# A change to a kernel

A Trainium2 kernel in raw Bass. Each change is traced through the code before it is run; then its result is given, and at the end why.

## The inputs

From the reference program:

~~~python
kernel_name = 'mk_perceiver_d2_seqx_r4_fcc7f2'
~~~

The reference program's inputs, by name, type and shape:

~~~text
x: float32 [32, 64, 256]
ctx_1024: float32 [32, 256, 256]
itok_BxS_0_511: int32 [32, 64]
fside_SxS2_0: float32 [64, 256]
L0_xattn_w_kv_comp: float32 [256, 64]
L0_xattn_w_q_down: float32 [256, 96]
L0_xattn_w_q_up: float32 [96, 1024]
L0_xattn_w_q_rope: float32 [96, 1024]
L0_xattn_w_k_up: float32 [64, 1024]
L0_xattn_w_k_rope: float32 [64, 64]
L0_xattn_w_v_up: float32 [64, 1024]
L0_xattn_w_out: float32 [1024, 256]
L0_attn_W_in: float32 [1024, 256]
L0_attn_conv_w: float32 [512, 4]
L0_attn_conv_b: float32 [512]
L0_attn_W_x: float32 [96, 512]
L0_attn_W_dt: float32 [512, 64]
L0_attn_b_dt: float32 [512]
L0_attn_A_log: float32 [512, 16]
L0_attn_Dp: float32 [512]
L0_attn_W_out: float32 [256, 512]
L0_ffn_gate_w: float32 [64, 256]
L0_ffn_gate_b: float32 [64]
L0_ffn_w1: float32 [64, 176, 256]
L0_ffn_w2: float32 [64, 256, 176]
L0_ffn_w3: float32 [64, 176, 256]
L0_ffn_ws1: float32 [352, 256]
L0_ffn_ws2: float32 [256, 352]
L0_ffn_ws3: float32 [352, 256]
L1_xattn_Wq: float32 [16, 256, 16]
L1_xattn_bq: float32 [16, 16]
L1_xattn_Wk: float32 [16, 256, 16]
L1_xattn_bk: float32 [16, 16]
L1_xattn_Wv: float32 [16, 256, 16]
L1_xattn_bv: float32 [16, 16]
L1_xattn_Wo: float32 [256, 256]
L1_xattn_bo: float32 [256]
L1_attn_Wq: float32 [256, 256]
L1_attn_Wk: float32 [256, 256]
L1_attn_Wv: float32 [256, 256]
L1_attn_Wo: float32 [256, 256]
L1_ffn_w_router: float32 [256, 64]
L1_ffn_b_router: float32 [64]
L1_ffn_we_gate: float32 [64, 256, 128]
L1_ffn_we_up: float32 [64, 256, 128]
L1_ffn_we_down: float32 [64, 128, 256]
L1_ffn_ws_gate: float32 [256, 128]
L1_ffn_ws_up: float32 [256, 128]
L1_ffn_ws_down: float32 [128, 256]
~~~

## The kernel

This version passes the check below. Parts that the changes do not touch are left out, as marked.

~~~python
from contextlib import ExitStack
import numpy as np
import concourse.bass as bass
from concourse import mybir
F32 = mybir.dt.float32
I32 = mybir.dt.int32
U32 = mybir.dt.uint32
ALU = mybir.AluOpType
ACT = mybir.ActivationFunctionType
AX_X = mybir.AxisListType.X
P = 128
B, S, D = 32, 64, 256
SK = 256
T = B * S
NT = T // P
KD = D // P
H = 16
# ... lines 18 to 22 left out
DI, NST, DTR, KC = 512, 16, 64, 4
# ... lines 24 to 26 left out
E = 64
CAP0, K0, I0, SI0 = 128, 6, 176, 352
K1, F1, NGR, TOPG, RSCALE = 8, 128, 8, 4, 2.5
# ... lines 30 to 35 left out
HK = 16
class Stage:
    def __init__(self, nc, name):
        self.nc, self.name, self.ctx, self.sems = nc, name, ExitStack(), {}
    def sb(self, name, shape, dt=F32):
        return self.ctx.enter_context(self.nc.sbuf_tensor(f"{self.name}_{name}", shape, dt))
    def ps(self, name, shape):
        return self.ctx.enter_context(self.nc.psum_tensor(f"{self.name}_{name}", shape, F32))
    def sem(self, name, u=0):
        if (name, u) not in self.sems:
            self.sems[name, u] = self.nc.alloc_semaphore(f"{self.name}_{name}{u}")
        return self.sems[name, u]
def bc(ap, shape):
    return ap.broadcast_to(shape)
class LayerNorm:
# ... lines 51 to 58 left out
    def vector_stats(self, v):
# ... lines 60 to 75 left out
        v.reciprocal(self.rstd[:, :], self.tmp[:, 1, :]).then_inc(st.sem("ln_rstd"), 1)
# ... lines 77 to 81 left out
    def vector_tile(self, v, p, u):
        st, X, t = self.st, self.e["X"], 2 * p + u
        v.wait_ge(st.sem("xs_free", u), p)
        v.tensor_scalar(self.xs[:, u, :], X[:, t, :], self.mean[:, bass.ds(t, 1)],
                        self.rstd[:, bass.ds(t, 1)], ALU.subtract, ALU.mult).then_inc(st.sem("xs_ready", u), 1)
# ... lines 87 to 111 left out
    def step(p, j, begun=lag + 1, over=0):
        for i in order or range(lag + 1):
            a = j + lag - i
            if parts[i] and over <= i < begun:
                parts[i](p + a // R, a % R)
    for j in range(-lag, 0):
        step(0, j, begun=lag + j + 1)
# ... lines 119 to 126 left out
def stage_mla(nc, e, d):
    st = Stage(nc, "a")
    sb, ps, sem = st.sb, st.ps, st.sem
# ... lines 130 to 132 left out
    with st.ctx:
# ... lines 134 to 162 left out
        sc = sb("sc", [P, 2, H, 4])
# ... lines 164 to 166 left out
        seen = sb("seen", [P, NT, LOOK])
# ... lines 168 to 180 left out
        with nc.Block() as block:
            @block.sync
            def _(sp):
                for dst, src in LOADS:
                    sp.dma_start(dst, src).then_inc(sem("weights"), 16)
# ... lines 186 to 229 left out
            def _(a):
# ... lines 231 to 245 left out
                def mean(p, u):
# ... lines 247 to 251 left out
                    a.dma_start(mean_v[bass.ds(2 * p + u, 1), :], mrow[:, u, :, :].rearrange("p b c -> p (b c)")).then_inc(sem("mean_stored", u), 16)
# ... lines 253 to 264 left out
            def _(v):
# ... lines 266 to 281 left out
                v.tensor_tensor(idx[:, :, :], idx[:, :, :], bc(rows[:, 0, None, :], [P, LOOK, NT]), ALU.add).then_inc(sem("seg"), 1)
# ... lines 283 to 304 left out
        with nc.Block() as block:
            @block.gpsimd
            def _(g):
# ... lines 308 to 315 left out
                def products(p, u):
# ... lines 317 to 319 left out
                    g.tensor_tensor(prod2[:, :, :], q[:, u], bc(kg[:, u, 2:3, :], [P, H, W2]), ALU.mult).then_inc(sem("prod2", u), 1)
                def weighted(p, u):
                    g.wait_ge(sem("probs", u), p + 1)
                    g.wait_ge(sem("ol_free", u), p)
                    for j in range(LOOK):
                        g.tensor_tensor(ol[:, u, j], bc(sc[:, u, :, j:j + 1], [P, H, KVC]),
                                        bc(kg[:, u, j:j + 1, 0:KVC], [P, H, KVC]), ALU.mult).then_inc(sem("ol", u), 1)
# ... lines 327 to 360 left out
            def _(a):
# ... lines 362 to 370 left out
                def exps(p, u):
                    a.wait_ge(sem("shifted", u), p + 1)
                    a.activation(sc[:, u, :, 0:LOOK], sc[:, u, :, 0:LOOK], ACT.Exp).then_inc(sem("exp", u), 1)
# ... lines 374 to 379 left out
            def _(v):
                def front(p, u):
                    v.wait_ge(sem("kg", u), 48 * p)
                    v.tensor_copy(idxt[:, u, 0:LOOK], idx[:, :, bass.ds(2 * p + u, 1)].rearrange("p j o -> p (j o)")).then_inc(sem("idxt", u), 1)
                    ln.vector_tile(v, p, u)
                def scores(p, u):
# ... lines 386 to 388 left out
                    v.tensor_tensor(kra[:, u, 0], kk, bc(cosq[:, None, :], [P, LOOK, RD]), ALU.mult).then_inc(sem("kra", u), 1)
                    v.tensor_tensor(kra[:, u, 1, :, 0:hf], kk[:, :, hf:RD], bc(sinq[:, None, 0:hf], [P, LOOK, hf]), ALU.mult).then_inc(sem("kra", u), 1)
                    v.tensor_tensor(kra[:, u, 1, :, hf:RD], kk[:, :, 0:hf], bc(sinq[:, None, hf:RD], [P, LOOK, hf]), ALU.mult).then_inc(sem("kra", u), 1)
# ... lines 392 to 395 left out
                    for j in range(LOOK - 1):
                        v.tensor_tensor(prod[:, :, :], q[:, u], bc(kg[:, u, j:j + 1, :], [P, H, W2]), ALU.mult).then_inc(sem("prod"), 1)
                        v.wait_ge(sem("prod"), 2 * t + j + 1)
                        v.tensor_reduce(sc[:, u, :, j], prod[:, :, :], AX_X, ALU.add).then_inc(sem("sdot", u), 1)
                        v.wait_ge(sem("sdot", u), 2 * p + j + 1)
                    v.wait_ge(sem("prod2", u), p + 1)
                    v.tensor_reduce(sc[:, u, :, 2], prod2[:, :, :], AX_X, ALU.add).then_inc(sem("prod2_used", u), 1)
# ... lines 403 to 407 left out
                    v.tensor_reduce(mx[:, u, 0, :], s3, AX_X, ALU.max).then_inc(sem("smax", u), 1)
                    v.wait_ge(sem("smax", u), p + 1)
                    v.tensor_tensor(s3, s3, bc(mx[:, u, 0, :, None], [P, H, LOOK]), ALU.subtract).then_inc(sem("shifted", u), 1)
                    v.wait_ge(sem("exp", u), p + 1)
                    v.tensor_reduce(mx[:, u, 1, :], s3, AX_X, ALU.add).then_inc(sem("ssum", u), 1)
                    v.wait_ge(sem("ssum", u), p + 1)
                    v.reciprocal(mx[:, u, 2, :], mx[:, u, 1, :]).then_inc(sem("srec", u), 1)
                    v.wait_ge(sem("srec", u), p + 1)
                    v.tensor_tensor(s3, s3, bc(mx[:, u, 2, :, None], [P, H, LOOK]), ALU.mult).then_inc(sem("probs", u), 1)
# ... lines 417 to 428 left out
def stage_mamba(nc, e, d):
    st = Stage(nc, "b")
    sb, ps, sem = st.sb, st.ps, st.sem
    X, ident = e["X"], e["ident"]
    NB, CQ = GT // S, 2
# ... lines 434 to 437 left out
    with st.ctx:
# ... lines 439 to 486 left out
        with nc.Block() as block:
            @block.sync
            def _(sp):
                for dst, src in LOADS:
                    sp.dma_start(dst, src).then_inc(sem("weights"), 16)
                def load(g, nq, first=False):
# ... lines 493 to 497 left out
                    for k in range(2):
                        src = rows[bass.ds(g, 1), k * NST + CQ * nq:k * NST + CQ * nq + CQ, :].rearrange("o n t -> (o n t)")
                        sp.dma_start(bcb[:, nq % 2, k].rearrange("p n t -> p (n t)"), src.partition_broadcast(P)).then_inc(sem("bcast", nq % 2), 16)
# ... lines 501 to 536 left out
                def step(g, i):
                    s, c, nq = i % HB, i % NCH, i // NCH
                    if nq == 0:
                        pe.wait_ge(sem("y", c), g)
                    pe.wait_ge(sem("hc", s), PG * g + i // HB + 1)
                    for j in range(CQ):
                        mm = pe.matmul(psy[:, c, :], ident[:, :], h[:, s, j, :], start=(nq == 0 and j == 0),
                                       stop=(nq == NQ - 1 and j == CQ - 1))
                    mm.then_inc(sem("h_free", s), 1)
                    if i == NQ * NCH - 1:
                        pe.wait_ge(sem("yz"), NCH * (g + 1))
                        for t in range(GT // P):
                            out = [pso, ln.psT][t % 2]
                            pe.wait_ge(sem("x_added", t % 2), 2 * g + t // 2)
                            for cc in range(NCH):
                                mm = pe.matmul(out[:, 0:D], yz[:, cc, t * P:(t + 1) * P], wout[:, cc, :], start=(cc == 0), stop=(cc == NCH - 1))
                            mm.then_inc(sem("out", t % 2), 1)
                interleave(pe, piece, step, TENSOR_AT)
            @block.scalar
            def _(a):
# ... lines 557 to 563 left out
                def piece(g, r):
# ... lines 565 to 580 left out
                    elif r == 9:
# ... lines 582 to 586 left out
                        a.dma_start(rows[bass.ds(g, 1)].rearrange("o n t -> (o n) t"), dbc[DTR:DTR + 2 * NST, :]).then_inc(sem("rows_stored"), 16)
                    elif 10 <= r < 14:
# ... lines 589 to 592 left out
                        src = psw[:, (9 + c) % 2, :]
                        carry_waits(a, sem("passed_act"))
                        a.activation(buf(delta, g)[:, c, :], src, ACT.Relu, bias=bdt[:, c:c + 1])
                        a.activation(th[:, c, :], src, ACT.Abs, bias=bdt[:, c:c + 1]).then_inc(sem("psw_free", (9 + c) % 2), 1)
# ... lines 597 to 602 left out
                def step(g, i):
                    s, c, nq = i % DB, i % NCH, i // NCH
                    if i == 0:
                        a.wait_ge(sem("delta"), g + 1)
                        a.wait_ge(sem("A_neg"), 1)
                    a.wait_ge(sem("scan", s), PD * g + i // DB)
                    carry_waits(a, sem("passed_act"))
                    dv = buf(delta, g)[:, c, :].rearrange("p (b l) -> p b l", b=NB)[:, :, 1:S]
                    for j in range(CQ):
                        n = CQ * nq + j
                        ins = a.activation(dA[:, s, j, :].rearrange("p (b l) -> p b l", b=NB)[:, :, 1:S], dv, ACT.Exp,
                                           scale=A[:, c, n:n + 1])
                    ins.then_inc(sem("dA", s), 1)
# ... lines 616 to 618 left out
            def _(g_):
# ... lines 620 to 630 left out
                def step(g, i):
                    s, c, nq = i % HB, i % NCH, i // NCH
                    g_.wait_ge(sem("h_free", s), PG * g + i // HB)
                    if c == 0:
                        g_.wait_ge(sem("bcast", nq % 2), 32 * (NQ // 2 * g + nq // 2 + 1))
                    carry_waits(g_, sem("passed_pool"))
                    g_.tensor_tensor(h[:, s], bc(buf(dx, g)[:, c:c + 1, :], [P, CQ, GT]), bcb[:, nq % 2, 0], ALU.mult).then_inc(sem("bx", s), 1)
                interleave(g_, piece, step, POOL_AT)
            @block.vector
            def _(v):
# ... lines 641 to 648 left out
                def piece(g, r):
                    if r < NCH:
                        wait_bank(v, "psw_free", g, r, 1)
                        acc = buf(xz, g)[:, r, :].rearrange("p (b l) -> p b l", b=NB)
                        v.tensor_scalar(acc, xcp[:, r, :, 0:S], convw[:, r, 0:1], convb[:, r:r + 1], ALU.mult, ALU.add).then_inc(sem("cv", r), 1)
# ... lines 654 to 657 left out
                def step(g, i):
                    s, q, c, nq = i % HB, i % DB, i % NCH, i // NCH
                    k = PG * g + i // HB
                    v.wait_ge(sem("dA", q), PD * g + i // DB + 1)
                    v.wait_ge(sem("bx", s), k + 1)
                    hs = h[:, s].rearrange("p j n -> p (j n)")
                    v.tensor_tensor_scan(hs, dA[:, q].rearrange("p j n -> p (j n)"), hs, 0.0, ALU.mult, ALU.add).then_inc(sem("scan", q), 1)
                    v.wait_ge(sem("scan", q), PD * g + i // DB + 1)
                    v.tensor_tensor(h[:, s], h[:, s], bcb[:, nq % 2, 1], ALU.mult).then_inc(sem("hc", s), 1)
                    if nq == NQ - 1:
                        v.wait_ge(sem("h_free", s), k + 1)
                        if c < 2:
                            v.wait_ge(sem("out", c), 2 * g)
                        v.scalar_tensor_tensor(yz[:, c, :], buf(xz, g)[:, c, :], Dp[:, c:c + 1], psy[:, c, :], ALU.mult, ALU.add).then_inc(sem("y", c), 1)
                        v.wait_ge(sem("y", c), g + 1)
                        v.tensor_tensor(yz[:, c, :], yz[:, c, :], buf(xz, g)[:, NCH + c, :], ALU.mult).then_inc(sem("yz"), 1)
                    if i == NQ * NCH - 1:
                        for t in range(GT // P):
                            out = [pso, ln.psT][t % 2]
                            v.wait_ge(sem("out", t % 2), 2 * g + t // 2 + 1)
                            xt = X[:, bass.ds(4 * g + t, 1), :].rearrange("p o d -> p (o d)")
                            v.tensor_tensor(xt, xt, out[:, 0:D], ALU.add).then_inc(sem("x_added", t % 2), 1)
                interleave(v, piece, step, VECTOR_AT)
def stage_moe(nc, e, d, layer):
    st = Stage(nc, f"m{layer}")
    sb, ps, sem = st.sb, st.ps, st.sem
    X, ident = e["X"], e["ident"]
    capped = layer == 0
    K = K0 if capped else K1
    NB_ = E if capped else NB1
# ... lines 688 to 692 left out
    R = 4
    with st.ctx:
        xnT = sb("xnT", [P, KD, T])
        gslot = sb("gslot", [P, NT, K], U32)
        wts = sb("wts", [P, NT, K])
# ... lines 698 to 700 left out
        with r.ctx:
# ... lines 702 to 707 left out
            sc, sel = r.sb("sc", [P, NT, E]), r.sb("sel", [P, NT, E])
            ex = r.sb("ex", [P, NT, E])
            row = r.sb("row", [P, 4, NT])
            top, topi, topf = r.sb("top", [P, NT, 8]), r.sb("topi", [P, NT, 8], U32), r.sb("topf", [P, NT, 8])
            oh, pr = r.sb("oh", [P, NT, K, E]), r.sb("pr", [P, NT, K, E])
            mask = r.sb("mask", [P, NT, E])
            before = r.sb("before", [P, NT + 1, E])
# ... lines 715 to 731 left out
            with nc.Block() as block:
                @block.sync
                def _(sp):
                    for dst, src in LOADS:
                        sp.dma_start(dst, src).then_inc(rs("weights"), 16)
# ... lines 737 to 774 left out
                def _(a):
                    ln.scalar_std(a)
                    with a.Fori(0, NT // 2) as p:
                        for u in range(2):
# ... lines 779 to 784 left out
                            a.activation(sc[:, bass.ds(t, 1), :].rearrange("p o e -> p (o e)"), psc[:, 8 * u, :], ACT.Copy).then_inc(rs("logits_out", u), 1)
                    if capped:
                        a.wait_ge(rs("shifted"), 1)
                        a.activation(ex[:, :, :], sc[:, :, :], ACT.Exp).then_inc(rs("exp"), 1)
                    else:
                        for u in range(2):
                            a.wait_ge(rs("logits_out", u), NT // 2)
                        a.activation(ex[:, :, :], sc[:, :, :], ACT.Exp, scale=-1.0).then_inc(rs("exp"), 1)
                @block.gpsimd
                def _(g):
# ... lines 795 to 798 left out
                    with g.Fori(0, NT // 2) as p:
                        for u in range(2):
                            t = 2 * p + u
                            g.wait_ge(rs("scattered", u), 16 * K * p)
                            carry_waits(g, rs("passed_pool"))
                            g.tensor_copy(ids[:, u, :], sloti[:, bass.ds(t, 1), :].rearrange("p o k -> p (o k)")).then_inc(rs("ids"), 1)
                            g.tensor_copy(idt[:, u:u + 1], tokid[:, bass.ds(t, 1)]).then_inc(rs("ids"), 1)
# ... lines 806 to 811 left out
                    for u in range(2):
                        g.wait_ge(rs("scattered", u), 16 * K * (NT // 2))
                @block.vector
                def _(v):
                    v.wait_ge(rs("weights"), W_ALL)
                    n_step = [0]
                    def step(ins):
                        n_step[0] += 1
                        ins.then_inc(rs("chain"), 1)
                        v.wait_ge(rs("chain"), n_step[0])
# ... lines 822 to 830 left out
                    if capped:
                        step(v.tensor_reduce(row[:, 0, :], sc[:, :, :], AX_X, ALU.max))
                        v.tensor_tensor(sc[:, :, :], sc[:, :, :], bc(row[:, 0, :, None], NE), ALU.subtract).then_inc(rs("shifted"), 1)
# ... lines 834 to 838 left out
                    else:
# ... lines 840 to 842 left out
                        step(v.tensor_tensor(sel[:, :, :], sc[:, :, :], bc(gb[:, None, :], NE), ALU.add))
                        for t in range(NT):
                            for k in range(NGR):
                                ins = v.max(gt8[:, t, k, :], sel[:, t, 8 * k:8 * k + 8])
                        step(ins)
                        step(v.tensor_tensor(gs[:, :, :], gt8[:, :, :, 0], gt8[:, :, :, 1], ALU.add))
                        for t in range(NT):
                            ins = v.max(top[:, t, :], gs[:, t, :])
                        step(ins)
                        for t in range(NT):
                            ins = v.max_index(topi[:, t, :], top[:, t, :], gs[:, t, :])
                        step(ins)
                        step(v.tensor_copy(topf[:, :, 0:TOPG], topi[:, :, 0:TOPG]))
                        g4 = pr[:, :, 0:TOPG, 0:NGR]
                        step(v.tensor_tensor(pr[:, :, 0, 0:NGR], bc(iota[:, None, 0:NGR], [P, NT, NGR]), bc(topf[:, :, 0:1], [P, NT, NGR]), ALU.is_equal))
                        for k in range(1, TOPG):
                            step(v.tensor_tensor(pr[:, :, k, 0:NGR], bc(iota[:, None, 0:NGR], [P, NT, NGR]), bc(topf[:, :, k:k + 1], [P, NT, NGR]), ALU.is_equal))
                        step(v.tensor_reduce(gm[:, :, :], g4.rearrange("p t k g -> p t g k"), AX_X, ALU.add))
                        step(v.tensor_tensor(sel[:, :, :].rearrange("p t (g k) -> p t g k", k=8), sel[:, :, :].rearrange("p t (g k) -> p t g k", k=8),
                                             bc(gm[:, :, :, None], [P, NT, NGR, 8]), ALU.mult))
                    for t in range(NT):
                        ins = v.max(top[:, t, :], sel[:, t, :])
                    step(ins)
                    for t in range(NT):
                        ins = v.max_index(topi[:, t, :], top[:, t, :], sel[:, t, :])
                    step(ins)
                    step(v.tensor_copy(topf[:, :, :], topi[:, :, :]))
                    for k in range(K):
# ... lines 871 to 886 stand in the diff
                        step(v.tensor_tensor(before[:, t + 1, :], before[:, t, :], pst[:, t, :], ALU.add))
                    step(v.tensor_tensor(sel[:, :, :], before[:, 0:NT, :], psl[:, :, :], ALU.add))
                    if capped:
                        step(v.tensor_scalar(ex[:, :, :], sel[:, :, :], float(CAP0), DROPPED, ALU.is_ge, ALU.mult))
                        step(v.tensor_tensor(sel[:, :, :], sel[:, :, :], ex[:, :, :], ALU.add))
                        step(v.tensor_tensor(sel[:, :, :], sel[:, :, :], bc(base[:, None, :], NE), ALU.add))
                    else:
# ... lines 894 to 900 left out
                        step(v.tensor_tensor(sel[:, :, :], sel[:, :, :], bc(nb[:, 3:4, :], NE), ALU.add))
                        for n in range(2):
                            step(v.tensor_scalar(ex[:, n, :], nb[:, 2, :], iotab[:, n:n + 1], None, ALU.is_le))
                        step(v.tensor_reduce(ebc[:, :], ex[:, 0:2, :], AX_X, ALU.add))
                        v.tensor_scalar(ebc[:, :], ebc[:, :], float(E - 1), None, ALU.min).then_inc(rs("ebc"), 1)
                        v.wait_ge(rs("ebt"), 1)
                        step(v.tensor_copy(ebrow[:, :], psc[0:1, 0:4, :].rearrange("p a b -> p (a b)")[:, 0:NB_]))
                    for k in range(K):
                        ins = v.tensor_tensor(pr[:, :, k, :], oh[:, :, k, :], sel[:, :, :], ALU.mult)
# ... lines 910 to 915 stand in the diff
                        step(v.tensor_scalar(slotf[:, :, :], slotf[:, :, :], float(SLOTS0 - 1), None, ALU.min))
                    step(v.tensor_copy(gslot[:, :, :], slotf[:, :, :]))
        x = Stage(nc, f"m{layer}x")
        xs = x.sem
        with x.ctx:
# ... lines 921 to 929 left out
            psx = [x.ps(f"psx{u}", [P, 512]) for u in range(2)]
            psh = [x.ps(f"psh{u}", [P, 2, NBW, P] if capped else [P, 4, NBW, P]) for u in range(2)]
            psyy = [x.ps(f"psy{u}", [P, 512]) for u in range(2)]
            NR = NB_ // R
            def used(p, j):
                return (R // 2) * p + j // 2
            with nc.Block() as block:
                @block.sync
                def _(sp):
                    sp.dma_start(tabi[:, :, :], slot_tok.rearrange("(n r p) o -> r n (p o)", p=P, r=TR)).then_inc(xs("table"), 16)
                    def weights(p, j):
                        b = R * p + j
                        if not capped:
                            b = sp.value_load(ebrow[0:1, bass.ds(b, 1)], min_val=0, max_val=E - 1)
                        sp.dma_start(w13[:, j].rearrange("p k g n i -> p (k g n i)"), d[f"m{layer}_w13"][bass.ds(b, 1)].rearrange("o p n -> (o p) n")).then_inc(xs("w", j), 16)
                        sp.dma_start(w2[:, j].rearrange("p n d -> p (n d)"), d[f"m{layer}_w2"][bass.ds(b, 1)].rearrange("o p n -> (o p) n")).then_inc(xs("w", j), 16)
# ... lines 946 to 952 left out
                def _(g):
                    g.wait_ge(xs("tok"), NTR)
                    with g.Fori(0, NR) as p:
                        for j in range(R):
# ... lines 957 to 959 left out
                            g.tensor_copy(tokb[:, j, :], tok[:, bass.ds(R * p + j, 1)]).then_inc(xs("tokb", j), 1)
# ... lines 961 to 997 left out
                def _(a):
# ... lines 999 to 1008 left out
                    def store(p, j):
                        u = j % 2
                        a.wait_ge(xs("yb", u), used(p, j) + 1)
                        a.dma_start(y.rearrange("(b p) d -> b p d", p=P)[bass.ds(R * p + j, 1)].rearrange("o p d -> (o p) d"), yb[:, j, :]).then_inc(xs("y_stored", j), 16)
                    in_steps(a, [rows, gate, store], NR, R)
                    for j in range(R):
                        a.wait_ge(xs("y_stored", j), 16 * NR)
# ... lines 1016 to 1035 left out
        with c.ctx:
# ... lines 1037 to 1043 left out
            with nc.Block() as block:
# ... lines 1045 to 1049 left out
                def _(g):
                    with g.Fori(0, NT // 2) as p:
                        for u in range(2):
                            g.wait_ge(cs("yg", u), 16 * K * p)
                            g.wait_ge(cs("yg_used", u), p)
                            carry_waits(g, cs("passed_pool"))
                            g.tensor_copy(gi[:, u, :], gslot[:, bass.ds(2 * p + u, 1), :].rearrange("p o k -> p (o k)")).then_inc(cs("gi", u), 1)
# ... lines 1057 to 1092 left out
                def _(v):
                    with v.Fori(0, NG) as g:
# ... lines 1095 to 1103 left out
                        for t in range(4):
# ... lines 1105 to 1110 left out
                            v.wait_ge(cs("yg", u), 16 * K * (k_ + 1))
                            carry_waits(v, cs("passed_dve"))
                            for k in range(K):
                                ins = v.scalar_tensor_tensor(xt, yg[:, u, k, :], wts[:, bass.ds(4 * g + t, 1), k:k + 1].rearrange("p o k -> p (o k)"),
                                                             xt, ALU.mult, ALU.add)
                                if k < K - 1:
                                    ins.then_inc(cs("acc", u), 1)
                                    v.wait_ge(cs("acc", u), (K - 1) * k_ + k + 1)
                                    carry_waits(v, cs("passed_dve"))
                            ins.then_inc(cs("yg_used", u), 1)
# ... lines 1121 to 1124 left out
def stage_cross(nc, e, d):
    st = Stage(nc, "x")
    sb, ps, sem = st.sb, st.ps, st.sem
    X, ident = e["X"], e["ident"]
    F2, HP, NR = 2, H // 2, 4
    ISC = float(HK) ** -0.5
    with st.ctx:
        wq, wk, wv, wo = (sb(n, [P, KD, D]) for n in ("wq", "wk", "wv", "wo"))
        bq, bk, bv = (sb(n, [P, F2]) for n in ("bq", "bk", "bv"))
        bo, one = sb("bo", [1, D]), sb("one", [1, P])
        maskr, bm = sb("maskr", [P, SK]), sb("bm", [P, 2])
# ... lines 1136 to 1142 left out
        pT = sb("pT", [P, 2, HP, 2, P])
# ... lines 1144 to 1150 left out
        with q.ctx:
            ln = LayerNorm(q, e)
            pq = [q.ps(f"pq{n}", [P, GT]) for n in range(2)]
            with nc.Block() as block:
                @block.sync
                def _(sp):
                    for dst, src in LOADS:
                        sp.dma_start(dst, src).then_inc(qs("weights"), 16)
# ... lines 1159 to 1174 left out
                def _(a):
# ... lines 1176 to 1180 left out
                    with a.Fori(0, NG) as g:
                        for f in range(F2):
                            a.wait_ge(qs("q_done", f), g + 1)
                            carry_waits(a, qs("passed_act"))
                            a.activation(qT[:, f, bass.ds(GT * g, GT)], pq[f][:, :], ACT.Identity, bias=bq[:, f:f + 1]).then_inc(qs("q_out", f), 1)
# ... lines 1186 to 1194 left out
        psO = ps("psO", [P, 512])
# ... lines 1196 to 1205 left out
        with nc.Block() as block:
# ... lines 1207 to 1215 left out
            def _(g):
                with g.Fori(0, NT) as p:
                    for u in range(2):
                        g.wait_ge(sem("s_done", u), p)
                        carry_waits(g, sem("passed_pool"))
                        for f in range(F2):
                            ins = g.tensor_tensor(qblk[:, u, f], bc(qT[:, f, bass.ds(P * p + S * u, S)].rearrange("p (o n) -> p o n", o=1), [P, 2, S]),
                                                  bc(bm[:, :, None], [P, 2, S]), ALU.mult)
                        ins.then_inc(sem("qblk", u), 1)
            @block.tensor
            def _(pe):
# ... lines 1227 to 1249 left out
                def turn(p, u, h):
                    b = 2 * p + u
                    for n in range(2):
                        pe.wait_ge(sem("pT", n), 2 * b + h)
                        for i in range(4):
                            hp, t = 4 * h + 2 * n + i // 2, i % 2
# ... lines 1256 to 1273 left out
                def step(p, u, joined, ahead):
                    b = 2 * p + u
                    pe.wait_ge(sem("exp", u), p + 1)
                    turn(p, u, 0)
                    if joined:
                        turn_oc(p - 1)
                    if ahead:
                        keys(p + 1, u)
                    turn(p, u, 1)
                    if joined:
                        project(p - 1)
                    if ahead:
                        scores(p + 1, u)
                    for n in range(2):
                        pe.wait_ge(sem("pT", n), 2 * b + 2)
                    pe.wait_ge(sem("v_out"), b + 1)
                    pe.wait_ge(sem("oc"), b)
                    if joined:
                        pe.wait_ge(sem("x_added"), p)
                    for hp in range(HP):
                        r, f = hp // 2, hp % 2
                        for t in range(2):
                            mm = pe.matmul(psO[:, hp * 32:hp * 32 + 32], pT[:, u, hp, t, :], val[:, u, t, f * P + 32 * r:f * P + 32 * r + 32],
                                           start=(t == 0), stop=(t == 1))
                    mm.then_inc(sem("o_done", u), 1)
                    if ahead:
                        values(p + 1, u)
# ... lines 1301 to 1305 left out
            def _(a):
                def keys(p, u):
                    a.wait_ge(sem("s_done", u), p)
                    a.wait_ge(sem("k_done"), 2 * p + u + 1)
                    for f in range(F2):
                        ins = a.activation(kT[:, u, f, :], psK[:, f, :], ACT.Identity, bias=bk[:, f:f + 1])
                    ins.then_inc(sem("k_out"), 1)
# ... lines 1313 to 1316 left out
                def exps(p, u):
                    a.wait_ge(sem("nm", u), p + 1)
                    a.wait_ge(sem("rsum", u), p)
                    for hp in range(HP):
                        ins = a.activation(s[:, u, hp, :], s[:, u, hp, :], ACT.Exp, bias=nm[:, u, hp:hp + 1], scale=ISC,
                                           accum_out=sm[:, u, hp:hp + 1])
                    ins.then_inc(sem("exp", u), 1)
                def turned(p, u, h):
                    a.wait_ge(sem("p_turned", 1), 2 * (2 * p + u) + h + 1)
                    a.activation(pT[:, u, 4 * h + 2:4 * h + 4].rearrange("p h t n -> p (h t n)"), psP[1][:, :], ACT.Copy).then_inc(sem("pT", 1), 1)
                def finish(p):
                    a.wait_ge(sem("y_done"), p)
                    a.wait_ge(sem("oc_turned"), p + 1)
                    for f in range(F2):
                        ins = a.activation(oT[:, f, :], psO[:, f * P:(f + 1) * P], ACT.Identity, bias=bv[:, f:f + 1])
                    ins.then_inc(sem("oT"), 1)
# ... lines 1333 to 1337 left out
                def step(p, u, joined, ahead):
                    turned(p, u, 0)
                    if joined:
                        finish(p - 1)
                    if ahead:
                        keys(p + 1, u)
                    turned(p, u, 1)
                    if u == 0:
                        exps(p, 1)
                    elif ahead:
                        exps(p + 1, 0)
                    if ahead:
                        values(p + 1, u)
                schedule(a, start, step, finish)
            @block.vector
            def _(v):
                def scores(p, u, ahead):
# ... lines 1355 to 1359 left out
                    for hp in range(HP):
                        r, f = hp // 2, hp % 2
                        ins = v.tensor_tensor_reduce(s[:, u, hp, :], psS[:, r, f, :], maskr[:, :], 1.0, -3.0e38, ALU.add, ALU.max,
                                                     mx[:, u, hp:hp + 1])
                    ins.then_inc(sem("masked"), 1)
                    v.wait_ge(sem("masked"), b + 1)
                    v.tensor_scalar(nm[:, u, :], mx[:, u, :], -ISC, None, ALU.mult).then_inc(sem("nm", u), 1)
                def turned(p, u, h):
                    v.wait_ge(sem("p_turned", 0), 2 * (2 * p + u) + h + 1)
                    v.tensor_copy(pT[:, u, 4 * h:4 * h + 2].rearrange("p h t n -> p (h t n)"), psP[0][:, :]).then_inc(sem("pT", 0), 1)
# ... lines 1370 to 1372 left out
                def step(p, u, joined, ahead):
                    turned(p, u, 0)
                    turned(p, u, 1)
                    if joined:
                        finish(p - 1)
                    if ahead:
                        scores(p + 1, u, True)
                    v.wait_ge(sem("exp", u), p + 1)
                    v.reciprocal(rs_[:, u, :], sm[:, u, :]).then_inc(sem("rsum", u), 1)
                    v.wait_ge(sem("rsum", u), p + 1)
                    v.wait_ge(sem("oc_turned"), p)
                    v.wait_ge(sem("o_done", u), p + 1)
                    for h2 in range(2):
                        lo = S * h2
                        src = psO[lo:lo + S, 0:HP * 32].rearrange("p (r f c) -> p r f c", r=NR, f=F2)[:, :, :, HK * h2:HK * h2 + HK]
                        w = bc(rs_[lo:lo + S, u, :].rearrange("p (r f) -> p r f", f=F2)[:, :, :, None], [S, NR, F2, HK])
                        out = oc[S * u:S * u + S, :].rearrange("p (f r c) -> p r f c", f=F2, r=NR)[:, :, :, HK * h2:HK * h2 + HK]
                        ins = v.tensor_tensor(out, src, w, ALU.mult)
                    ins.then_inc(sem("oc"), 1)
                def finish(p):
                    v.wait_ge(sem("y_done"), p + 1)
                    carry_waits(v, sem("passed_dve"))
                    xt = X[:, bass.ds(p, 1), :].rearrange("p o d -> p (o d)")
                    v.tensor_tensor(xt, xt, psO[:, 0:D], ALU.add).then_inc(sem("x_added"), 1)
                schedule(v, start, step, finish)
def stage_self(nc, e, d):
    st = Stage(nc, "s")
    sb, ps, sem = st.sb, st.ps, st.sem
    X, ident = e["X"], e["ident"]
    F2, HP, NR = 2, H // 2, 4
    ISC = float(HK) ** -0.5
    with st.ctx:
        wq, wqs, wk, wks, wv, wo = (sb(n, [P, KD, D]) for n in ("wq", "wqs", "wk", "wks", "wv", "wo"))
        cos, sin = sb("cos", [P, S]), sb("sin", [P, S])
        causal, bm = sb("causal", [P, S]), sb("bm", [P, 2])
        xnT = sb("xnT", [P, KD, T])
        qT, kT = sb("qT", [P, F2, T]), sb("kT", [P, F2, T])
        vall = sb("vall", [P, NT, D])
        q = Stage(nc, "sq")
        qs = q.sem
        with q.ctx:
            ln = LayerNorm(q, e)
            xts = q.sb("xts", [P, 2, KD, P])
            ra = q.sb("ra", [P, 2, 2, GT])
            psv = q.ps("psv", [P, 512])
            pr = [[q.ps(f"pr{n}{m}", [P, GT]) for m in range(2)] for n in range(2)]
            LOADS = [(wq[:, :, :], d["s_wq"]), (wqs[:, :, :], d["s_wqs"]), (wk[:, :, :], d["s_wk"]), (wks[:, :, :], d["s_wks"]),
                     (wv[:, :, :], d["s_wv"]), (wo[:, :, :], d["s_wo"]), (cos[:, :], d["s_cos"]), (sin[:, :], d["s_sin"]),
                     (causal[:, :], d["s_causal"]), (bm[:, :], d["pair_mask"])]
            W_ALL = 16 * len(LOADS)
            UNITS = [(w, ws, out, f) for w, ws, out in ((wq, wqs, qT), (wk, wks, kT)) for f in range(F2)]
            with nc.Block() as block:
                @block.sync
                def _(sp):
                    for dst, src in LOADS:
                        sp.dma_start(dst, src).then_inc(qs("weights"), 16)
                    sp.wait_ge(qs("weights"), W_ALL)
                @block.tensor
                def _(pe):
# ... lines 1432 to 1440 left out
                    with pe.Fori(0, NG) as g:
                        for i, (w, ws, _, f) in enumerate(UNITS):
                            n = i % 2
                            pe.wait_ge(qs("turned", n), 4 * g + 2 * (i // 2))
                            for m, ww in enumerate((w, ws)):
                                for k in range(KD):
                                    mm = pe.matmul(pr[n][m][:, :], ww[:, k, f * P:(f + 1) * P], xnT[:, k, bass.ds(GT * g, GT)], start=(k == 0), stop=(k == KD - 1))
                            mm.then_inc(qs("qk", n), 1)
                @block.scalar
                def _(a):
                    ln.scalar_std(a)
                    with a.Fori(0, NT // 2) as p:
                        for u in range(2):
                            t = 2 * p + u
                            a.wait_ge(qs("v_done", u), p)
                            ln.scalar_tile(a, p, u, xnT[:, :, bass.ds(P * t, P)])
# ... lines 1457 to 1459 left out
                            a.activation(vall[:, bass.ds(t, 1), :].rearrange("p o d -> p (o d)"), psv[:, 0:D], ACT.Copy).then_inc(qs("v_out", u), 1)
                @block.vector
                def _(v):
# ... lines 1463 to 1467 left out
                    with v.Fori(0, NG) as g:
                        for i, (_, _, out, f) in enumerate(UNITS):
                            n = i % 2
                            v.wait_ge(qs("qk", n), 2 * g + i // 2 + 1)
                            shape = [P, GT // S, S]
                            for m, tab in enumerate((cos, sin)):
                                v.tensor_tensor(ra[:, n, m, :].rearrange("p (b s) -> p b s", s=S), pr[n][m][:, :].rearrange("p (b s) -> p b s", s=S),
                                                bc(tab[:, None, :], shape), ALU.mult).then_inc(qs("turned", n), 1)
# ... lines 1476 to 1482 stand in the diff
        pT = sb("pT", [P, 2, HP, P])
# ... lines 1484 to 1490 stand in the diff
            step(0, 0, False, True)
            step(0, 1, True, True)
            with eng.Fori(1, NP2 - 1) as p:
                step(p, 0, True, True)
                step(p, 1, True, True)
# ... lines 1496 to 1500 left out
        with nc.Block() as block:
            @block.gpsimd
            def _(g):
                def queries(p, u):
                    t = 2 * p + u
                    g.wait_ge(sem("s_done", u), p)
                    carry_waits(g, sem("passed_pool"))
                    for f in range(F2):
                        for b in range(2):
                            g.tensor_tensor(qblk[:, u, f, b], bc(qT[:, f, bass.ds(P * t + S * b, S)].rearrange("p (o n) -> p o n", o=1), [P, 2, S]),
# ... lines 1511 to 1522 stand in the diff
                    pass
                schedule(g, start, step, finish)
            @block.tensor
            def _(pe):
                def scores(p, u):
                    pe.wait_ge(sem("ready", u), p + 1)
                    pe.wait_ge(sem("masked", 1 - u), p + u)
                    for f in range(F2):
                        for b in range(2):
                            for r in range(NR):
                                o = (2 * f + b) * S
                                mm = pe.matmul(psS[:, r, o:o + S], qblk[32 * r:32 * r + 32, u, f, b].rearrange("p a n -> p (a n)"),
                                               kb[32 * r:32 * r + 32, u, f, S * b:S * b + S], start=True, stop=True)
                    mm.then_inc(sem("s_done", u), 1)
                def turn_oc(p, u, last=False):
                    pe.wait_ge(sem("oc"), 2 * p + u + 1)
                    if not last:
                        pe.wait_ge(sem("pT", 0), 2 * p + u + 2)
                    for f in range(F2):
                        mm = pe.transpose(psP[:, 0, f * P:(f + 1) * P], oc[:, f * P:(f + 1) * P], ident[:, :])
                    mm.then_inc(sem("oc_turned"), 1)
                def project(p, u, last=False):
                    pe.wait_ge(sem("oT"), 2 * p + u + 1)
                    if not last:
                        pe.wait_ge(sem("pT", 1), 2 * p + u + 2)
                    for f in range(F2):
                        mm = pe.matmul(psP[:, 1, 0:D], oT[:, f, :], wo[:, f, :], start=(f == 0), stop=(f == F2 - 1))
# ... lines 1550 to 1553 left out
                def step(p, u, joined, ahead):
                    t = 2 * p + u
                    pe.wait_ge(sem("exp", u), p + 1)
                    if joined:
                        pe.wait_ge(sem("oT"), t - 1)
                        pe.wait_ge(sem("x_added"), t - 1)
                    for h in range(2):
                        pe.wait_ge(sem("pT", h), t)
                        for i in range(4):
                            hp = 4 * h + i
                            mm = pe.transpose(psP[:, h, i * P:(i + 1) * P], s[:, u, hp // 2, hp % 2].rearrange("p b k -> p (b k)"), ident[:, :])
                        mm.then_inc(sem("p_turned", h), 1)
                    if joined:
                        turn_oc(*before(p, u))
                    if ahead:
                        scores(p + 1, u)
                    if joined:
                        project(*before(p, u))
                    for h in range(2):
                        pe.wait_ge(sem("pT", h), t + 1)
                    pe.wait_ge(sem("v_ready", u), p + 1)
# ... lines 1575 to 1583 stand in the diff
                    project(p, u, True)
                schedule(pe, start, step, finish)
            @block.scalar
            def _(a):
                def exps(p, u):
                    a.wait_ge(sem("shifted", u), p + 1)
# ... lines 1590 to 1592 left out
                def step(p, u, joined, ahead):
                    a.wait_ge(sem("p_turned", 0), 2 * p + u + 1)
                    a.activation(pT[:, u, 0:4].rearrange("p h n -> p (h n)"), psP[:, 0, :], ACT.Copy).then_inc(sem("pT", 0), 1)
                    if joined:
                        finish(*before(p, u))
                    if u == 0:
                        exps(p, 1)
                    elif ahead:
                        exps(p + 1, 0)
# ... lines 1602 to 1608 left out
            def _(v):
                def shifted(p, u, ahead):
# ... lines 1611 to 1616 left out
                    v.tensor_tensor(sv, psS[:, :, 0:4 * S].rearrange("p r (o k) -> p r o k", k=S), bc(causal[:, None, None, :], [P, NR, 4, S]),
                                    ALU.add).then_inc(sem("masked", u), 1)
                    v.wait_ge(sem("masked", u), p + 1)
                    v.tensor_reduce(mx[:, u, 0, :], flat, AX_X, ALU.max).then_inc(sem("max", u), 1)
                    v.wait_ge(sem("max", u), p + 1)
                    v.tensor_tensor(flat, flat, bc(mx[:, u, 0, :, None], [P, 4 * NR, S]), ALU.subtract).then_inc(sem("shifted", u), 1)
# ... lines 1623 to 1625 left out
                def step(p, u, joined, ahead):
                    t = 2 * p + u
                    v.wait_ge(sem("exp", u), p + 1)
                    v.tensor_reduce(mx[:, u, 1, :], s[:, u].rearrange("p r f b k -> p (r f b) k"), AX_X, ALU.add).then_inc(sem("sum", u), 1)
                    v.wait_ge(sem("p_turned", 1), t + 1)
                    v.tensor_copy(pT[:, u, 4:8].rearrange("p h n -> p (h n)"), psP[:, 1, :]).then_inc(sem("pT", 1), 1)
                    v.wait_ge(sem("sum", u), p + 1)
                    v.reciprocal(mx[:, u, 2, :], mx[:, u, 1, :]).then_inc(sem("rsum", u), 1)
                    v.wait_ge(sem("rsum", u), p + 1)
                    if joined:
                        finish(*before(p, u))
                    if ahead:
                        shifted(p + 1, u, True)
                    v.wait_ge(sem("oc_turned"), t)
                    v.wait_ge(sem("o_done", u), p + 1)
# ... lines 1641 to 1647 stand in the diff
                    ins.then_inc(sem("oc"), 1)
                def finish(p, u):
                    t = 2 * p + u
                    v.wait_ge(sem("y_done"), t + 1)
                    carry_waits(v, sem("passed_dve"))
                    xt = X[:, bass.ds(t, 1), :].rearrange("p o d -> p (o d)")
                    v.tensor_tensor(xt, xt, psP[:, 1, 0:D], ALU.add).then_inc(sem("x_added"), 1)
                schedule(v, start, step, finish)
def build(nc, d, out, stages):
    ctx = ExitStack()
    with ctx:
        X = ctx.enter_context(nc.sbuf_tensor("X", [P, NT, D], F32))
# ... lines 1660 to 1683 left out
def layout(i):
# ... lines 1685 to 1718 left out
    f["iota_e"] = np.arange(E, dtype=np.float32)
    f["slot_base"] = np.arange(E, dtype=np.float32) * CAP0
    f["iota_b"] = c(np.arange(2 * P, dtype=np.float32).reshape(2, P).T)
    f["tokid"] = c(np.arange(T, dtype=np.int32).reshape(NT, P).T)
    f["ltri"] = np.triu(np.ones((P, P), np.float32), 1)
    f["ones"] = np.ones((P, P), np.float32)
# ... lines 1725 to 1728 left out
    f["m0_w13"] = c(np.stack([w1, w3], 1).transpose(0, 5, 4, 1, 2, 3).reshape(E, P, -1))
    f["m0_w2"] = c(i["L0_ffn_w2"].reshape(E, D, 2, IH).transpose(0, 3, 2, 1).reshape(E, IH, -1))
    w1, w3 = (i[f"L0_ffn_{n}"].reshape(SB0, IH, KD, P) for n in ("ws1", "ws3"))
    f["m0_ws13"] = c(np.stack([w1, w3], 0).transpose(4, 3, 0, 1, 2))
# ... lines 1733 to 1735 left out
    f["m1_w13"] = c(np.stack([w1, w3], 1).transpose(0, 3, 2, 1, 4).reshape(E, P, -1))
    f["m1_w2"] = c(i["L1_ffn_we_down"])
    w1, w3 = (i[f"L1_ffn_{n}"].reshape(KD, P, F1) for n in ("ws_gate", "ws_up"))
    f["m1_ws13"] = c(np.stack([w1, w3], 0).transpose(2, 1, 0, 3).reshape(P, KD, 2, 1, F1))
    f["m1_ws2"] = c(i["L1_ffn_ws_down"].reshape(F1, 1, D))
    for n in "qkv":
        f[f"x_w{n}"] = c(by_row(i[f"L1_xattn_W{n}"].transpose(1, 0, 2).reshape(D, D)))
        f[f"x_b{n}"] = c(i[f"L1_xattn_b{n}"].reshape(2, P).T)
    f["x_wo"] = c(by_row(i["L1_xattn_Wo"].T))
    f["x_bo"] = c(i["L1_xattn_bo"].reshape(1, D))
    f["x_mask"] = c(i["fside_SxS2_0"])
    f["pair_mask"] = (np.arange(P)[:, None] // HK % 2 == np.arange(2)).astype(np.float32)
    swap = np.arange(D).reshape(H, 2, HK // 2)[:, ::-1].reshape(D)
    for n in "qk":
        w = i[f"L1_attn_W{n}"]
        f[f"s_w{n}"], f[f"s_w{n}s"] = c(by_row(w.T)), c(by_row(w[swap].T))
    f["s_wv"], f["s_wo"] = c(by_row(i["L1_attn_Wv"].T)), c(by_row(i["L1_attn_Wo"].T))
    cs, sn = rope_tables(np.arange(S), HK)
    f["s_cos"], f["s_sin"] = c(np.tile(cs.T, (P // HK, 1))), c(np.tile(sn.T, (P // HK, 1)))
    f["s_causal"] = np.where(np.arange(S)[None, :] > np.arange(P)[:, None] % S, NEG, 0.0).astype(np.float32)
# ... lines 1756 to 1760 left out
def kernel(**inputs):
# ... lines 1762 to 1764 left out
    arrays = layout({k: np.asarray(v) for k, v in inputs.items()})
# ... lines 1766 to 1772 left out
    return r.results[0]["out_x"].reshape(B, S, D)
~~~

## The check

Each version is built for the chip and then run in the instruction-level simulator with its race detector on. The run must end, and the outputs must be finite and agree with the reference within bounds. A version can fail by a data race, a semaphore race, a deadlock, NaN or inf, wrong values, a read of memory that it has not written, or a refusal by the build. The simulator fills memory that was never written with NaN and refuses most reads of bytes that still belong to an earlier tile. The race detector takes semaphore waits and drains, with what follows from them, as order. Queue order serves between TensorE's matmuls and transposes, except in the row-tile case below; on another engine it does not order a compute instruction's write after an earlier compute instruction's read, whatever the distance. It also counts as data races, when nothing orders them, two engines on one PSUM bank and 32-partition quadrant, reads included; two matmuls from different row tiles of one tiling mode into one bank and quadrant; and two Pool instructions in which different Q7 cores both read or both write the same 16 partitions, the cores being counted from each operand's start partition. A wait on an engine's compute instruction covers its earlier compute instructions. Most reads of SBUF or PSUM bytes last written under another tensor's name are refused, padding included.

## Change 1, to the kernel above

~~~diff
--- before.py
+++ after.py
@@ -871,16 +871,6 @@
                         ins = v.tensor_tensor(oh[:, :, k, :], bc(iota[:, None, :], NE), bc(topf[:, :, k:k + 1], NE), ALU.is_equal)
                     step(ins)
                     v.tensor_reduce(mask[:, :, :], oh[:, :, :, :].rearrange("p t k e -> p t e k"), AX_X, ALU.add).then_inc(rs("mask"), 1)
-                    for k in range(K):
-                        ins = v.tensor_tensor(pr[:, :, k, :], oh[:, :, k, :], sc[:, :, :], ALU.mult)
-                    step(ins)
-                    step(v.tensor_reduce(wts[:, :, :], pr[:, :, :, :], AX_X, ALU.add))
-                    if not capped:
-                        step(v.tensor_reduce(row[:, 0, :], wts[:, :, :], AX_X, ALU.add))
-                        step(v.tensor_scalar(row[:, 0, :], row[:, 0, :], 1e-20, None, ALU.add))
-                        step(v.reciprocal(row[:, 1, :], row[:, 0, :]))
-                        step(v.tensor_scalar(wts[:, :, :], wts[:, :, :], RSCALE, None, ALU.mult))
-                        step(v.tensor_tensor(wts[:, :, :], wts[:, :, :], bc(row[:, 1, :, None], [P, NT, K]), ALU.mult))
                     v.wait_ge(rs("ranks"), 1)
                     step(v.memset(before[:, 0, :], 0.0))
                     for t in range(NT):
@@ -910,6 +900,16 @@
                     step(ins)
                     step(v.tensor_reduce(slotf[:, :, :], pr[:, :, :, :], AX_X, ALU.add))
                     v.tensor_copy(sloti[:, :, :], slotf[:, :, :]).then_inc(rs("sloti"), 1)
+                    for k in range(K):
+                        ins = v.tensor_tensor(pr[:, :, k, :], oh[:, :, k, :], sc[:, :, :], ALU.mult)
+                    step(ins)
+                    step(v.tensor_reduce(wts[:, :, :], pr[:, :, :, :], AX_X, ALU.add))
+                    if not capped:
+                        step(v.tensor_reduce(row[:, 0, :], wts[:, :, :], AX_X, ALU.add))
+                        step(v.tensor_scalar(row[:, 0, :], row[:, 0, :], 1e-20, None, ALU.add))
+                        step(v.reciprocal(row[:, 1, :], row[:, 0, :]))
+                        step(v.tensor_scalar(wts[:, :, :], wts[:, :, :], RSCALE, None, ALU.mult))
+                        step(v.tensor_tensor(wts[:, :, :], wts[:, :, :], bc(row[:, 1, :, None], [P, NT, K]), ALU.mult))
                     if capped:
                         step(v.tensor_scalar(top[:, :, 0:K], slotf[:, :, :], float(SLOTS0), None, ALU.is_lt))
                         step(v.tensor_tensor(wts[:, :, :], wts[:, :, :], top[:, :, 0:K], ALU.mult))
@@ -1476,7 +1476,8 @@
                             v.wait_ge(qs("turned", n), 4 * g + 2 * (i // 2) + 2)
                             carry_waits(v, qs("passed_dve"))
                             v.tensor_tensor(out[:, f, bass.ds(GT * g, GT)], ra[:, n, 0, :], ra[:, n, 1, :], ALU.add).then_inc(qs("rotated", n), 1)
-        kb, vb = sb("kb", [P, 2, F2, P]), sb("vb", [P, 2, D])
+        kb = sb("kb", [P, 2, F2, P])
+        vb = sb("vb", [P, 2, 2, D])
         qblk = sb("qblk", [P, 2, F2, 2, 2, S])
         s = sb("s", [P, 2, NR, F2, 2, S])
         mx = sb("mx", [P, 2, 4, 4 * NR])
@@ -1484,7 +1485,7 @@
         oc, oT = sb("oc", [P, D]), sb("oT", [P, F2, P])
         psS = ps("psS", [P, NR, 512])
         psP = ps("psP", [P, 2, 512])
-        psO = ps("psO", [P, 2, 512])
+        psO = ps("psO", [P, HP, 2, 32])
         NP2 = NT // 2
         def schedule(eng, start, step, finish):
             start()
@@ -1511,12 +1512,16 @@
                                             bc(bm[:, :, None], [P, 2, S]), ALU.mult)
                     g.tensor_copy(kb[:, u], kT[:, :, bass.ds(P * t, P)]).then_inc(sem("ready", u), 1)
                 def start():
+                    g.memset(vb[:, :, :, :], 0.0).then_inc(sem("zeros"), 1)
                     queries(0, 0)
                     queries(0, 1)
+                    g.wait_ge(sem("zeros"), 1)
                 def step(p, u, joined, ahead):
                     g.wait_ge(sem("o_done", u), p)
                     carry_waits(g, sem("passed_pool"))
-                    g.tensor_copy(vb[:, u, :], vall[:, bass.ds(2 * p + u, 1), :].rearrange("p o d -> p (o d)")).then_inc(sem("v_ready", u), 1)
+                    for b in range(2):
+                        ins = g.tensor_copy(vb[S * b:S * b + S, u, b, :], vall[S * b:S * b + S, bass.ds(2 * p + u, 1), :].rearrange("p o d -> p (o d)"))
+                    ins.then_inc(sem("v_ready", u), 1)
                     if ahead:
                         queries(p + 1, u)
                 def finish(p, u):
@@ -1575,9 +1580,8 @@
                     pe.wait_ge(sem("oc"), t)
                     for hp in range(HP):
                         r, f = hp // 2, hp % 2
-                        for b in range(2):
-                            mm = pe.matmul(psO[:, b, hp * 32:hp * 32 + 32], pT[S * b:S * b + S, u, hp, :],
-                                           vb[S * b:S * b + S, u, f * P + 32 * r:f * P + 32 * r + 32], start=True, stop=True)
+                        mm = pe.matmul(psO[:, hp], pT[:, u, hp, :],
+                                       vb[:, u, :, f * P + 32 * r:f * P + 32 * r + 32], start=True, stop=True)
                     mm.then_inc(sem("o_done", u), 1)
                 def finish(p, u):
                     turn_oc(p, u, True)
@@ -1641,7 +1645,7 @@
                     for b in range(2):
                         for h2 in range(2):
                             lo = S * h2
-                            src = psO[lo:lo + S, b, 0:HP * 32].rearrange("p (r f c) -> p r f c", r=NR, f=F2)[:, :, :, HK * h2:HK * h2 + HK]
+                            src = psO[lo:lo + S, :, b, HK * h2:HK * h2 + HK].rearrange("p (r f) c -> p r f c", f=F2)
                             w = bc(mx[lo:lo + S, u, 2, :].rearrange("p (r f b) -> p r f b", f=F2, b=2)[:, :, :, b:b + 1], [S, NR, F2, HK])
                             out = oc[S * b:S * b + S, :].rearrange("p (f r c) -> p r f c", f=F2, r=NR)[:, :, :, HK * h2:HK * h2 + HK]
                             ins = v.tensor_tensor(out, src, w, ALU.mult)
~~~

### Trace

**Step 1. The hunks.**
- H1 (router, VectorE): removes the `wts` block (`pr = oh*sc`, reduce into `wts`, normalisation through `row`) from before `v.wait_ge(rs("ranks"), 1)`. Touches `pr`, `oh`, `sc`, `wts`, `row`, `chain`.
- H2: inserts the same block after `v.tensor_copy(sloti, slotf).then_inc(rs("sloti"), 1)`.
- H3: `vb` grows from `[P, 2, D]` to `[P, 2, 2, D]`.
- H4: `psO` goes from `[P, 2, 512]` to `[P, HP, 2, 32]`.
- H5 (Pool): a memset of `vb`, new semaphore `zeros`; the `vb` copy becomes two 64-partition copies.
- H6 (TensorE): one 128-row matmul per `hp` into `psO[:, hp]`.
- H7 (VectorE): new `src` view of `psO`.

**Step 2. H1, the waits that leave.** Each `step` increments `chain` and waits for the Python count `n_step`, so the counts follow the code order. The increments are only moved, and the total is unchanged. The removed block held only `chain` waits. After the `mask` reduce (reads `oh`, writes `mask`, no step) come the `ranks` wait and `memset(before[:, 0, :])`, which touch neither `oh` nor `mask`. The next `step` wait covers the earlier `mask` reduce.

**Step 3. H2, inputs at the new place.** Is `sc` or `oh` rewritten between the old and new place? The printed writes there go to `before`, `sel`, `ex`, `ebc`, `ebrow`, `pr`, `slotf` and `sloti`; neither name is among them. Lines 894 to 900 are left out, so whether `sc` or `row` is used there is not shown. Within the block, `row[:, 0]` and `row[:, 1]` are written before they are read.

**Step 4. H2, `pr` and its neighbours.** The moved writes to `pr` follow `step(v.tensor_reduce(slotf, pr, ...))`, whose wait orders the read of `pr` before them. The unstepped `sloti` copy reads `slotf` and writes `sloti`; the next instruction touches neither.

The capped branch later rewrites `slotf` with `ALU.min`. By then `step(ins)` on the moved products has waited on a later VectorE instruction, which covers the copy. `wts * top` now follows `step(tensor_reduce(wts ...))` and the stepped `is_lt`. This place is ordered.

In the uncapped layer the earlier use of `pr` as `g4` ends in a stepped reduce into `gm`.

**Step 5. H3 and H4, space.** `vb` grows from 2048 to 4096 bytes per partition, which is small. With HP = 8, `psO` is 8·2·32·4 = 2048 bytes, one bank instead of two. PSUM now holds `psS` 4 banks, `psP` 2 and `psO` 1, which is 7 of 8. `psO` is allocated after six whole banks, so it fills bank 6 exactly if `psS` starts on a bank boundary. Lines 1484 to 1490 show no other PSUM tensor.

**Step 6. H5, the memset.** Who writes the off-diagonal blocks `vb[0:64, u, 1]` and `vb[64:128, u, 0]`? The memset writes all of `vb` under its own name, once, and nothing overwrites those blocks afterwards.

`g.wait_ge(sem("zeros"), 1)` ends `start`, before the first `step` copy, so the copies follow the completed memset. `zeros` has one increment and one wait. TensorE reads `vb` after `v_ready`, which comes from a Pool instruction issued after that wait. The memset's neighbours, `queries(0, 0)` and `queries(0, 1)`, write `qblk` and `kb`, not `vb`.

**Step 7. H5, the two copies and the Q7 rule.** The check counts as a race two Pool instructions in which different cores both read or both write the same 16 partitions, with cores counted from each operand's start partition.
- b = 0: partitions 0–63, start 0, cores 0–3.
- b = 1: partitions 64–127, start 64, counted again as cores 0–3.

The two copies cover disjoint partitions, so they share no 16-partition group with each other.

**Step 8. The b = 1 copy against its full-width neighbours.** A 128-partition Pool instruction serves partitions 64–79 with core 4, while the b = 1 copy, counted from 64, serves them with core 0. The rule as worded speaks of partitions, not bytes. The order around the copy must therefore be checked.

Trip (0, 0):
- The memset is ordered by `zeros`.
- `start` issues memset, `queries(0, 0)`, `queries(0, 1)`, and then waits only on the memset's increment. That wait does not cover the later `queries` instructions.
- `g.wait_ge(sem("o_done", 0), 0)` passes at once.
- `carry_waits` is left out; its name and `passed_pool` semaphore are all that is printed, so no cover is claimed from it.

On the printed lines, the b = 1 copy is unordered against `g.tensor_copy(kb[:, u], kT[...])` of `queries(0, 1)`. One reads partitions 64–79 with core 0 and the other with core 4, and both also write there.

After the copy, `queries(1, 0)` waits `s_done[0] >= 1`. That follows from `ready[0]` = 1, an instruction before the copy, so the copy is not covered either.

Middle trip (3, 0): `o_done[0] >= 3` follows from `v_ready[0]` = 3, the copy of (2, 0). `queries(3, 0)` and `queries(3, 1)` were issued after that copy, and `queries(3, 1)` just before this step.

`o_done[0]` = 3 is raised in TensorE step (2, 0), after `scores(3, 0)`, which waited `ready[0] >= 4`. That covers `queries(3, 0)`. `queries(3, 1)` is consumed only in step (2, 1), so it remains unordered. The same gap stands at the last trip, (7, 0).

The Trainium skill, GPSIMD Engine Reference, warns that consecutive Pool instructions form no barrier between Q7 cores, so queue order closes nothing here. In the printed old Pool code of this block every operand started at partition 0; the change brings in the first offset start.

**Step 9. H6.** The contraction runs over 128 rows: rows 0–63 are batch 0 keys and rows 64–127 are batch 1 keys. The moving operand has shape [128, 2, 32] and the output [128, 2, 32], 256 bytes at offset 256·hp (hp = 7 ends at 2048). Column block b receives `pT[64b:64b+64]ᵀ · v_b` plus zeros, which is the old value.

All matmuls use the full row tile, so queue order holds between them. Each has start and stop set. A start clears the bank's written-bits but not its data, and nothing accumulates. `pe.wait_ge(sem("oc"), t)` orders them after VectorE's reads of the bank.

**Step 10. H7.** The old index was `[b, hp*32 + 16*h2 + c]` with hp = 2r + f. The new `[hp, b, 16*h2 + c]` with `(r f)` picks the same elements, shape [64, 4, 2, 16]. The reads follow `o_done`, and VectorE is the only printed reader of `psO`.

**Step 11. Forecast.** The router move, the space, the matmul and the read view all close. The open place is step 8: the Pool copy starting at partition 64 shares partitions 64–127 with 128-partition Pool instructions under different core numbering, and no printed wait orders them. The rule might apply only to the same bytes, in which case `zeros` would close the one overlap, and `carry_waits` is unseen. As the rule is worded, the expected first failure is a data race at trip (0, 0).

Verdict before the run: it fails with a data race (chance of passing: 40 in 100).

### Result

The version failed with a data race.

~~~text
RaceCondition: Serialization hazard (Pool instruction with Q7 core 4 reading SBUF partitions 64-79 then Pool instruction with Q7 core 0 reading SBUF partitions 64-79): the earlier instruction is Pool instruction #715 and engine Pool is only synchronized with Pool instructions through #705 when the current instruction issues; two Q7 cores both reading, or both writing, the same 16 SBUF partitions at the same time can corrupt data and hang the Pool engine (seen on trn2 hardware). Make the Pool engine wait for the earlier instruction's completion before it issues the current one.
Earlier instruction:
I-6347 :  PL TensorCopy out=[dt.float32@s_kb_set+256:[[512, 128], [1, 256]]] in=[dt.float32@s_kT_set+128:[[4096, 128], [2048, 2], [1, 128]]]  update:S[s_ready1]++1
Current instruction:
I-6352 :  PL TensorCopy out=[dt.float32@s_vb_set+65792:[[1024, 64], [1, 256]]] in=[dt.float32@s_vall_set+262144:[[4096, 64], [1, 256]]]  update:S[s_v_ready0]++1
~~~

## Trying a fix

Step 8 found it: #715 (I-6347) is the `kb` copy of `queries(0, 1)` on core 4; I-6352 is the b = 1 `vb` copy on core 0; Pool was synchronized only through #705. The repair must order both sides of the copy, since a following `queries` meets the same clash.

~~~diff
--- before.py
+++ after.py
@@ -1519,4 +1519,5 @@
                 def step(p, u, joined, ahead):
                     g.wait_ge(sem("o_done", u), p)
+                    g.wait_ge(sem("ready", 1 - u), p + 1 + (u if ahead else 0))
                     carry_waits(g, sem("passed_pool"))
                     for b in range(2):
@@ -1524,4 +1525,5 @@
                     ins.then_inc(sem("v_ready", u), 1)
                     if ahead:
+                        g.wait_ge(sem("v_ready", u), p + 1)
                         queries(p + 1, u)
                 def finish(p, u):
~~~

Before step (p, 0) the latest query is (p, 1), count p + 1 on `ready[1]`; before (p, 1) with `ahead` it is (p + 1, 0), count p + 2 on `ready[0]`, else p + 1. The `v_ready` wait at p + 1 covers both copies before the next query. All counted increments come from earlier Pool instructions, so no deadlock arises. The left-out router lines and `carry_waits` could still hide another fault, but a pass is expected. Chance of passing: 84 in 100.

The patched version passed the check.

The run confirms that the two waits close the race in the simulator. This cures the fault: each half copy is now ordered against the full-width queries on both sides. It gives up Pool overlap, also for the b = 0 copy, which had no clash. At (7, 1) the added `ready` wait is redundant: the latest query there is `queries(7, 1)`, counted on `ready[1]` and not on the `ready[0]` that the patch waits on, and the old wait `o_done[1] >= 7` already covers it through `scores(7, 1)`. The waits were not tested singly.

## Why change 1 failed

The check and its message give the deciding rule: Q7 cores are counted from each operand's start partition, and two cores must not both read, or both write, the same 16 partitions at once, even in different tensors. Before the change, every printed operand in this Pool block started at partition 0, so each group kept one core.

The message reports corruption and hangs on trn2. The Trainium skill, GPSIMD Engine Reference, confirms that consecutive Pool instructions overlap across cores; no chip run is shown.

The trace in hindsight. Step 8 decided it, naming the pair and the trip before the run. The result settles both doubts of step 11: the rule applies to partitions across different tensors, and the unseen `carry_waits` did not cover the earlier instruction. Steps 3, 5 and 8 rested partly on left-out lines. The patched version keeps every hunk of the change and adds only two waits, so no other hunk failed the check. The further unordered pairs of step 8, at `queries(1, 0)` and at trips (3, 0) and (7, 0), lay past the point where the first run stopped; the patch orders them too, and no run reported them separately.

To carry over. When a change gives a Pool instruction an operand that starts above partition 0, count the Q7 cores from that start. Then look for order, from a completion wait, a drain or what follows from them, against every Pool instruction before and after it in which a different core reads the same 16 partitions where this one reads, or writes them where this one writes, even on other tensors.
